# A change to a kernel

A Trainium2 kernel in raw Bass. Each change is traced through the code before it is run; then its result is given, and at the end why.

## The inputs

From the reference program:

~~~python
kernel_name = 'mk_macaron_d1_jaxref_r8_2db1e5'
~~~

The reference program's inputs, by name, type and shape:

~~~text
L0_attn_x: float32 [2, 1024, 128]
L0_attn_w_in: float32 [128, 128]
L0_attn_b_in: float32 [128]
L0_attn_a: float32 [128]
L0_attn_b: float32 [128]
L0_attn_w_out: float32 [128, 128]
L0_attn_b_out: float32 [128]
L0_ffn_Wqkv: float32 [6, 128, 3072]
L0_ffn_q_scale: float32 [6, 64]
L0_ffn_k_scale: float32 [6, 64]
L0_ffn_Wo: float32 [6, 1024, 128]
L0_ffn_ln_g: float32 [6, 128]
L0_ffn_ln_b: float32 [6, 128]
L0_ffn_W1: float32 [6, 128, 682]
L0_ffn_b1: float32 [6, 682]
L0_ffn_W2: float32 [6, 341, 128]
L0_ffn_b2: float32 [6, 128]
~~~

## The kernel

This version passes the check below. Parts that the changes do not touch are left out, as marked.

~~~python
from contextlib import ExitStack
import numpy as np
import concourse.bass as bass
from concourse import mybir
F32 = mybir.dt.float32
BF16 = mybir.dt.bfloat16
I32 = mybir.dt.int32
ALU = mybir.AluOpType
ACT = mybir.ActivationFunctionType
AX = mybir.AxisListType.X
P = 128
DEPTH, HEADS, DH, WIN = 6, 16, 64, 32
BATCH, SEQ = 2, 1024
INNER = HEADS * DH
PAIRS = HEADS // 2
POS = SEQ // P
TILES = BATCH * POS
LAYERS = 2 * DEPTH
N = DEPTH * TILES
T = LAYERS * TILES
SLOTS = BATCH * (POS + 1)
FH = P * 4 * 2 // 3
FC = (FH + 2) // 3
QK_SCALE = 8.0
NEG = -1.0e30
RAW_G = DEPTH * 6
RAW_B, RAW_C = RAW_G + DEPTH, RAW_G + 2 * DEPTH
RAW = RAW_C + 3
NORM_EPS2 = 1e-24
RSQ_A, RSQ_B, RSQ_C = 1.87616674, -1.25120934, 0.37504339
L_X, L_QKV, L_S, L_SM, L_AV, L_WO, L_F, L_F2 = 0, 1, 2, 3, 4, 4, 5, 6
M_X, M_NORM, M_T, M_IN, M_OUT, M_Z = 7, 8, 9, 10, 11, 12
FRONT = 6
UNROLL = 2
MID, MID_END = N - TILES + M_X - 1, N + M_Z
PREPARE = 3
X_NEXT = 4
GROUPS = ((0, 1), (1, X_NEXT), (X_NEXT, 10), (10, TILES))
OUT = T - TILES + L_F2 + 1
def macaron(nc, x_in, w_in, b_in, a_in, b_gain, w_out, b_out, w_qkv, q_scale, k_scale, w_o,
            ln_g, ln_b, w_1, b_1, w_2, b_2, c_rope, c_mask, c_ident, out):
    with ExitStack() as ctx:
        def sb(name, shape, dt=F32):
            return ctx.enter_context(nc.sbuf_tensor(name, [P] + shape, dt))
        def sem(name):
            return ctx.enter_context(nc.semaphore(name))
        Z = sb("Z", [SLOTS * P])
        rot = sb("rot", [2 * INNER])
        swp = sb("swp", [2 * INNER])
        xb = sb("xb", [TILES, P])
# ... lines 51 to 55 left out
        oT = sb("oT", [PAIRS, P])
# ... lines 57 to 61 left out
        rope = sb("rope", [4 * POS * DH])
        scl = sb("scl", [DEPTH + 1, 4, DH])
        w1 = sb("w1", [DEPTH * 2 * FH])
        w2 = sb("w2", [DEPTH * 3 * P])
        b1c = sb("b1c", [DEPTH * 2 * 3])
        mask = sb("mask", [2 * 512], BF16)
        idf = sb("idf", [P])
        idb = sb("idb", [P], BF16)
# ... lines 70 to 75 left out
        hT = sb("hT", [3, P])
# ... lines 77 to 92 left out
        raw = sb("raw", [P])
        rawT = sb("rawT", [RAW])
# ... lines 95 to 99 left out
        mx_t = sb("mx_t", [P])
        mbh = sb("mbh", [P])
        ys = sb("ys", [2, P])
        winT = sb("winT", [P])
        woutT = sb("woutT", [P])
        boB = sb("boB", [P])
        proj = ctx.enter_context(nc.psum_tensor("proj", [P, 2, 512], F32))
        sps = ctx.enter_context(nc.psum_tensor("sps", [P, 2, 512], F32))
        tps = ctx.enter_context(nc.psum_tensor("tps", [P, PAIRS, P], F32))
        ops = ctx.enter_context(nc.psum_tensor("ops", [P, 2, 512], F32))
        d_id = sem("d_id")
        d_x = [sem(f"d_x{n}") for n in range(3)]
        d_tab = [sem(f"d_tab{n}") for n in range(2)]
        d_mask = sem("d_mask")
        d_raw, d_mlp, d_late = sem("d_raw"), sem("d_mlp"), sem("d_late")
# ... lines 115 to 120 left out
        s_idb, s_mask = sem("s_idb"), sem("s_mask")
        c_rawp, c_raw = sem("c_rawp"), sem("c_raw")
# ... lines 123 to 128 left out
        m_xT, m_bh, m_y, m_bo = [sem(n) for n in ("m_xT", "m_bh", "m_y", "m_bo")]
        m_x2, m_st2, m_ag2, m_ve2, m_rs2, m_z = [sem(n) for n in ("m_x2", "m_st2", "m_ag2", "m_ve2", "m_rs2", "m_z")]
# ... lines 131 to 135 left out
        p_O, p_wo, p_xnT, p_f2 = [sem(n) for n in ("p_O", "p_wo", "p_xnT", "p_f2")]
        a_xT, a_qT, a_kT, a_pT, a_oT = [sem(n) for n in ("a_xT", "a_qT", "a_kT", "a_pT", "a_oT")]
        a_sq = [sem(f"a_sq{c}") for c in range(4)]
        a_v = [sem(f"a_v{c}") for c in range(2)]
        a_car = sem("a_car")
# ... lines 141 to 144 left out
        v_rs = sem("v_rs")
        v_mx, v_sub, v_sum, v_rec = [sem(n) for n in ("v_mx", "v_sub", "v_sum", "v_rec")]
        v_z1, v_h, v_z = [sem(n) for n in ("v_z1", "v_h", "v_z")]
        g_add, g_nm = [[sem(f"{n}{g}") for g in range(2)] for n in ("g_add", "g_nm")]
        g_tab0, g_tab, g_rstd, g_nrm = sem("g_tab0"), sem("g_tab"), sem("g_rstd"), sem("g_nrm")
        RS_STEPS = 12
        block = ctx.enter_context(nc.Block())
        class Step:
            def __init__(self, eng, reg, s, memo, ffn=None):
                self.eng, self.reg, self.s, self.memo, self.ffn = eng, reg, s, memo, ffn
            def on(self, lag):
                return self.reg is not None or 0 <= self.s - lag < T
            def mid(self, lag):
                if self.reg is not None or not 0 <= self.s - lag - (N - TILES) < TILES:
                    return None
                return self.s - lag - (N - TILES)
            def wait_mid(self, sm, lag):
                if self.reg is None:
                    t = min(self.s - lag - (N - TILES), TILES - 1)
                    if t >= 0:
                        self.eng.wait_ge(sm, t + 1)
            def val(self, key, f):
                if key not in self.memo:
                    self.memo[key] = self.eng.snap(f())
                return self.memo[key]
            def tile(self, lag):
                if self.reg is None:
                    return self.s - lag
                return self.reg + (self.s - lag)
            def parity(self, lag):
                return (self.s - lag) % 2
            def wait(self, sm, lag, per=1, base=0):
                if self.reg is None:
                    u = min(self.s - lag, T - 1)
                    if u < 0:
                        return
                    self.eng.wait_ge(sm, (u + 1) * per + base)
                elif per == 1:
                    self.eng.wait_ge(sm, self.count(lag, base))
                else:
                    c = (self.s - lag + 1) * per + base
                    self.eng.wait_ge(sm, self.val(("w", per, c), lambda: self.reg * per + c))
            def count(self, lag, base=0):
                c = self.s - lag + 1 + base
                return self.val(("w", c), lambda: self.reg + c)
            def wait_pair(self, sms, lag, per):
                if self.reg is None:
                    u = min(self.s - lag, T - 1)
                    if u >= 0:
                        self.eng.wait_ge(sms[u % 2], (u // 2 + 1) * per)
                else:
                    c = (self.s - lag) // 2 * per + per
                    self.eng.wait_ge(sms[(self.s - lag) % 2],
                                     self.val(("w", per // 2, c), lambda: self.reg * (per // 2) + c))
            def wait_even(self, sm, lag):
                if self.reg is None:
                    u = self.s - lag
                    if u >= 0:
                        self.eng.wait_ge(sm, u // 2 + 1)
                else:
                    c = (self.s - lag) // 2 + 1
                    self.eng.wait_ge(sm, self.val(("even", c), lambda: self.reg // 2 + c))
            def wait_within(self, sm, lag, per, n):
                c = (self.s - lag) * per + n
                if self.reg is None:
                    self.eng.wait_ge(sm, c)
                else:
                    self.eng.wait_ge(sm, self.val(("w", per, c), lambda: self.reg * per + c))
            def off(self, name, lag, f):
                if self.reg is None:
                    return f(self.tile(lag))
                return self.val((name, self.s - lag), lambda: f(self.tile(lag)))
            def slot(self, lag, back=0, part=0):
                return self.off(("slot", back, part), lag,
                                lambda u: (u % TILES + (u // POS) % 2 + 1 - back) * P + part)
            def layer(self, lag, width):
                return self.off(("layer", width), lag, lambda u: ((u // TILES) % DEPTH) * width)
            def layer_parity(self, lag, width):
                return self.off(("lp", width), lag, lambda u: ((u // TILES) % 2) * width)
        def unrolled(eng, step, first, end, between=None):
            for s in range(first, end):
                step(Step(eng, None, s, {}))
                if between is not None:
                    between(s)
        def looped(eng, step, first, end, layer=None):
            odd = first % 2
            assert (end - first) % UNROLL == 0
            with eng.Fori(first - odd, end - odd, UNROLL) as i:
                memo = {}
                for j in range(UNROLL):
                    step(Step(eng, i, odd + j, memo, layer))
        def pipeline(eng, step, between=None, mid_end=MID_END, end=T, last=T + L_F2):
            unrolled(eng, step, 0, FRONT, between)
            looped(eng, step, FRONT, MID)
            unrolled(eng, step, MID, mid_end)
            looped(eng, step, mid_end, end)
            unrolled(eng, step, end, last)
# ... lines 242 to 254 left out
        def heads(ap):
            return ap.rearrange("p (h d) -> p h d", d=DH)
        def halves(ap):
            return ap.rearrange("p (h a d) -> p h a d", a=2, d=DH // 2)
        def tiles3(ap):
            return ap.rearrange("p (t d) -> p t d", d=P)
        CHUNKS = PAIRS
        WQ = 3 * INNER // CHUNKS
        Q_CHUNKS = -(-2 * INNER // WQ)
        FIRST_Q, FIRST_O = CHUNKS - Q_CHUNKS + 1, 1
        W_Q, W_O = L_S, L_WO
# ... lines 266 to 280 left out
        late_consts = [(boB[:, :], b_out.partition_broadcast(P)),
                       (w2[FH - 2 * FC:FH - 2 * FC + 1, :].rearrange("p (l c n) -> p l c n", l=DEPTH, c=3)[:, :, 2, :],
                        b_2.rearrange("(a l) n -> a l n", a=1))]
# ... lines 284 to 290 left out
            def load_q(layer, at_q, at):
                sp.dma_start(wq[:, :, :].rearrange("p a n -> p (a n)")[:, at_q],
                             w_qkv[layer].rearrange("a p n -> p (a n)")[:, at]).then_inc(d_wq, 16)
            def load_o(layer, at_o, rows):
                sp.dma_start(wo[:, at_o], w_o[layer].rearrange("a p n -> (a p) n")[rows]).then_inc(d_wo, 16)
# ... lines 296 to 330 left out
            def shift(k, lag, dst, sm):
                hf, cut = P // 2, P - 16
                new, tail, left = k.slot(lag), k.slot(lag, 0, hf), k.slot(lag, 1, hf)
                sp.dma_start(dst[:, 0:hf], Z[:, bass.ds(new, hf)]).then_inc(sm, 16)
                sp.dma_start(dst[1:cut + 1, hf:P], Z[0:cut, bass.ds(tail, hf)]).then_inc(sm, 16)
                sp.dma_start(dst[cut + 1:P, hf:P], Z[cut:P - 1, bass.ds(tail, hf)]).then_inc(sm, 16)
                sp.dma_start(dst[0:1, hf:P], Z[P - 1:P, bass.ds(left, hf)]).then_inc(sm, 16)
            def load_x(n, ts):
                sp.dma_start(xb[:, ts, :], x_tiles[:, ts, :]).then_inc(d_x[n], 16)
            load_x(0, slice(0, 1))
            load_x(1, slice(1, X_NEXT))
            def between(s):
                if s == 0:
                    load_q(slice(0, 1), slice(INNER, 2 * INNER), slice(INNER, 2 * INNER))
                    for c in range(FIRST_Q - 1):
                        w = INNER // (FIRST_Q - 1)
                        at = slice(2 * INNER + c * w, 2 * INNER + (c + 1) * w)
                        if c == 0:
                            sp.wait_ge(d_wq, 16)
                        load_q(slice(0, 1), at, at)
                elif s == 1:
                    for dst, src in raws:
                        sp.dma_start(dst, src).then_inc(d_raw, 16)
                    sp.dma_start(wo[:, 0:PAIRS * P].rearrange("p (c n) -> p c n", n=P),
                                 w_o[0].rearrange("(c p) n -> p c n", p=P)).then_inc(d_wo, 16)
                    for dst, src in mlp_consts:
                        sp.dma_start(dst, src).then_inc(d_mlp, 16)
                elif s == 2:
                    for dst, src in late_consts:
                        sp.dma_start(dst, src).then_inc(d_late, 16)
# ... lines 361 to 391 left out
        def _(pe):
            mm, tr = nc.tensor.matmul, nc.tensor.transpose
            def weights(k, lag, sm, chunks):
                n = chunks - CHUNKS + (FIRST_Q if sm is d_wq else FIRST_O)
                if k.reg is None:
                    pe.wait_ge(sm, ((k.tile(lag) // TILES) * CHUNKS + n) * 16)
                else:
                    pe.wait_ge(sm, k.off(("weights", n), lag, lambda u: ((u // TILES) * CHUNKS + n) * 16))
            wq2 = wq[:, :, :].rearrange("p a n -> p (a n)")
            def project(k, c):
                w = k.layer_parity(L_QKV, 3 * INNER)
                mm(proj[:, c % 2, :], xsT[:, k.parity(L_QKV), :],
                   wq2[:, bass.ds(w + c * 512, 512)], start=True, stop=True).then_inc(p_qkv[c], 1)
            def values(k, c):
                w = k.layer_parity(L_S, 3 * INNER)
                mm(proj[:, c, :], xsT[:, k.parity(L_S), :], wq2[:, bass.ds(w + (4 + c) * 512, 512)],
                   start=True, stop=True).then_inc(p_v[c], 1)
            def transpose_rot(g, done):
                for p in range(PAIRS):
                    last = tr(tps[:, p, :], rot[:, g * INNER + p * P:g * INNER + (p + 1) * P], idf[:, :])
                last.then_inc(done, 1)
            def hidden(k, a):
                at = (k.ffn if k.reg is not None else (k.s - L_F) // TILES % DEPTH) * 2 * FH
                for c in range(3):
                    rows = min(FC, FH - c * FC)
                    last = mm(proj[0:rows, a, c * P:(c + 1) * P],
                              w1[:, at + a * FH + c * FC:at + a * FH + c * FC + rows],
                              xnT[:, :], start=True, stop=True, skip_group_check=True)
                last.then_inc(p_f[a], 1)
            def scores(k):
                first = k.off("first", L_S, lambda u: ((POS - 1 - u % POS) // (POS - 1)) * 512)
                par = k.parity(L_S)
                for ty in range(2):
                    m = mask[:, bass.ds(first, 512)] if ty == 0 else mask[:, 0:512]
                    mm(sps[:, ty, :], idb[:, :], m, start=True, stop=False, skip_group_check=True)
                for p in range(PAIRS):
                    for g in range(2):
                        for hp, ty in ((0, 0), (1, 1), (0, 1), (1, 0)):
                            w = 2 * ty + g
                            at = par * P + w * WIN
                            rows = slice(hp * DH, (hp + 1) * DH)
                            to = g * 64 + hp * WIN
                            last = mm(sps[to:to + WIN, ty, p * 64:p * 64 + 64], qT[rows, p, w * WIN:(w + 1) * WIN],
                                      kT[rows, p, at:at + 2 * WIN], start=False, stop=True, skip_group_check=True)
                last.then_inc(p_S, 1)
# ... lines 437 to 450 left out
            def step(k):
                if k.on(L_QKV):
                    if k.reg is None and k.s == L_QKV:
                        pe.wait_ge(d_wq0, 16)
                    else:
                        weights(k, L_QKV, d_wq, Q_CHUNKS)
                    k.wait(a_xT, L_QKV)
                    for c in (1, 0):
                        k.wait((v_h, a_gelu)[c], L_F + 1)
                        if k.reg is None:
                            k.wait(a_v[c], L_S + 1)
                            k.wait(v_ab[2 + c], L_QKV + 1)
                        project(k, c)
                if k.on(L_AV):
                    k.wait(a_pT, L_AV)
                    if k.reg is None and k.s == L_AV:
                        pe.wait_ge(c_bp, 1)
                    k.wait(d_vb, L_AV, per=32)
                    k.wait(v_z1, L_WO + 1)
                    k.wait(v_z, L_F2 + 1, base=TILES)
                    k.wait_mid(m_bh, M_IN + 1)
                    k.wait_mid(m_x2, M_OUT + 1)
                if k.on(L_S):
                    k.wait(g_nm[0], L_S)
                    k.wait(a_xT, L_X + 1)
                    k.wait(a_xnT, L_F + 1)
                    k.wait_mid(m_xT, M_T + 1)
                    transpose_rot(0, p_qT)
                if k.on(L_AV):
# ... lines 480 to 484 left out
                        k.wait(v_ab[c - 2], L_QKV)
                        project(k, c)
                if k.on(L_S):
                    k.wait(g_nm[1], L_S)
                    k.wait(a_qT, L_S)
                    transpose_rot(1, p_kT)
                if k.on(L_WO):
                    weights(k, L_WO, d_wo, CHUNKS)
                    k.wait(a_oT, L_WO)
                    w = k.layer_parity(L_WO, PAIRS * P)
                    for p in range(PAIRS):
                        last = mm(ops[:, 0, 0:P], oT[:, p, :], wo[:, bass.ds(w + p * P, P)], start=(p == 0),
                                  stop=(p == PAIRS - 1))
                    last.then_inc(p_wo, 1)
                if k.on(L_SM):
                    k.wait(g_nrm, L_SM)
                    k.wait(a_kT, L_S)
                    k.wait(a_xnT, L_F + 1)
                    for p in range(PAIRS):
                        last = tr(tps[:, p, :], prob[:, p, :, :].rearrange("p a b -> p (a b)"), idf[:, :])
                    last.then_inc(p_pT, 1)
                if k.on(L_F2):
                    if k.reg is None and k.s == L_F2:
                        pe.wait_ge(d_late, 16 * len(late_consts))
                    k.wait(v_h, L_F2)
                    k.wait(a_oT, L_AV)
                    if k.mid(M_IN) is not None:
                        k.wait_mid(m_xT, M_IN)
                        mm(ops[:, 1, 0:P], winT[:, :], mx_t[:, :], start=True, stop=True, skip_group_check=True)
                    if k.mid(M_OUT) is not None:
                        k.wait_mid(m_y, M_OUT)
                        mm(ops[:, 1, P:2 * P], ys[:, k.mid(M_OUT) % 2, :], woutT[:, :], start=True, stop=True,
                           skip_group_check=True)
                    at = k.layer(L_F2, 3 * P)
                    for c in range(3):
                        last = mm(ops[:, 1, 3 * P:4 * P], hT[0:FC, c, :], w2[0:FC, bass.ds(at + c * P, P)],
                                  start=(c == 0), stop=(c == 2))
                    last.then_inc(p_f2, 1)
                if k.on(L_S):
                    weights(k, L_S, d_wq, CHUNKS)
                    k.wait(v_ab[3], L_QKV)
                    values(k, 1)
                if k.on(L_F):
                    k.wait(a_xn, L_F)
                    k.wait(a_kT, L_S)
                    k.wait(a_pT, L_SM)
                    tr(tps[:, 0, :], xn[:, :], idf[:, :]).then_inc(p_xnT, 1)
                if k.on(L_S):
                    k.wait(v_ab[2], L_QKV)
                    values(k, 0)
                if k.on(L_X):
                    k.wait(a_kT, L_S)
                    k.wait(a_pT, L_SM)
                    if k.mid(M_T) is not None:
                        k.wait_mid(m_xn, M_T)
                        tr(tps[:, 5, :], mx_n[:, :], idf[:, :])
                    k.wait_pair(d_xs, L_X, 64)
                    tr(tps[:, 4, :], xs[:, k.parity(L_X), :], idf[:, :]).then_inc(p_xT, 1)
                if k.on(L_F):
                    k.wait(a_xnT, L_F)
                    if k.reg is None and k.s in (L_F, L_F + 1):
                        pe.wait_ge(c_w1, 2 if k.s == L_F else DEPTH)
                    for a in (1, 0):
                        k.wait(a_v[a], L_S)
                        hidden(k, a)
                if k.on(L_S):
                    k.wait(v_sub, L_S + 1)
                    k.wait(v_rs, L_QKV, per=RS_STEPS)
                    k.wait(a_qT, L_S)
                    k.wait(a_kT, L_S)
                    if k.parity(L_S) == 0:
                        k.wait_even(a_car, L_S)
                    if k.reg is None and k.s == L_S:
                        pe.wait_ge(s_idb, 1)
                        pe.wait_ge(s_mask, 1)
                    scores(k)
            def between(s):
                if s != PREPARE:
                    return
                pe.wait_ge(d_raw, 16 * len(raws))
                pe.wait_ge(d_mlp, 16 * len(mlp_consts))
                tr(ops[:, 1, 0:RAW], raw[0:RAW, :], idf[0:RAW, 0:RAW])
                tr(ops[:, 1, P:2 * P], winT[:, :], idf[:, :])
                tr(ops[:, 1, 2 * P:3 * P], woutT[:, :], idf[:, :]).then_inc(c_rawp, 1)
                pe.wait_ge(c_raw, 1)
                for n in range(DEPTH):
                    for a in range(2):
                        for c in range(3):
                            rows = min(FC, FH - c * FC)
                            at = 2 * n * FH + a * FH + c * FC
                            to = c * 2 * DEPTH + n * 2 + a
                            last = mm(ops[0:rows, 0, to:to + 1], w1[:, at:at + rows],
                                      rawT[:, RAW_B + n:RAW_B + n + 1], start=True, stop=True, skip_group_check=True)
                last.then_inc(c_bps, 1)
            pe.wait_ge(d_id, 16)
            pe.wait_ge(c_zero, 1)
            pe.wait_ge(c_zero2, 1)
            pipeline_by_layer(pe, step, between)
        @block.scalar
        def _(act):
            fn, cp = nc.scalar.activation, nc.scalar.copy
            def square(k, c):
                k.wait(p_qkv[c], L_QKV)
                fn(sq[:, c * 512:(c + 1) * 512], proj[:, c % 2, :], ACT.Square).then_inc(a_sq[c], 1)
            def values(k, c):
                k.wait(p_v[c], L_S)
                cp(va[:, k.parity(L_S), c * 512:(c + 1) * 512], proj[:, c, :]).then_inc(a_v[c], 1)
            def step(k):
                if k.on(L_QKV):
# ... lines 594 to 631 left out
                if k.on(L_F):
                    k.wait(p_xnT, L_F)
                    k.wait(p_f[0], L_F + 1)
                    cp(xnT[:, :], tps[:, 0, :]).then_inc(a_xnT, 1)
                if k.on(L_S):
                    k.wait(p_O, L_S + 2)
                    k.wait(d_vb, L_S + 1, per=32)
                    values(k, 1)
                    values(k, 0)
                if k.on(L_F):
                    k.wait(p_f[1], L_F)
                    k.wait(v_h, L_F + 1)
                    at = k.layer(L_F, 2)
                    for c in range(3):
# ... lines 646 to 649 left out
                if k.on(L_X):
                    k.wait(p_xT, L_X)
                    k.wait(p_v[0], L_X + 2)
                    cp(xsT[:, k.parity(L_X), :], tps[:, 4, :]).then_inc(a_xT, 1)
                if k.mid(M_T) is not None:
                    k.wait(p_xT, L_X)
                    cp(mx_t[:, :], tps[:, 5, :]).then_inc(m_xT, 1)
            def between(s):
                if s == 0:
                    act.dma_start(prob[:, :, :, :].rearrange("p a b c -> p (a b c)"), c_mask).then_inc(d_mask, 16)
                    act.dma_start(xb[:, X_NEXT:, :], x_tiles[:, X_NEXT:, :]).then_inc(d_x[2], 16)
                    for dst, src in tabs[1]:
                        act.dma_start(dst, src).then_inc(d_tab[1], 16)
                    act.wait_ge(d_id, 16)
                    cp(idb[:, :], idf[:, :]).then_inc(s_idb, 1)
                elif s == 1:
                    act.wait_ge(d_mask, 16)
                    cp(mask[:, :], prob[:, :, :, :].rearrange("p a b c -> p (a b c)")).then_inc(s_mask, 1)
                elif s == PREPARE:
                    act.wait_ge(c_rawp, 1)
                    cp(rawT[:, :], ops[:, 1, 0:RAW])
                    cp(winT[:, :], ops[:, 1, P:2 * P])
                    cp(woutT[:, :], ops[:, 1, 2 * P:3 * P]).then_inc(c_raw, 1)
                    act.wait_ge(c_bps, 1)
                    act.wait_ge(c_raw, 1)
                if s >= PREPARE:
                    for n in range(2 * (s - PREPARE), 2 * (s - PREPARE) + 2):
                        at = w1[:, 2 * n * FH:2 * (n + 1) * FH]
                        fn(at, at, ACT.Copy, scale=rawT[:, RAW_G + n:RAW_G + n + 1]).then_inc(c_w1, 1)
                if s == FRONT - 1:
                    fn(siga[:, :], rawT[:, RAW_C + 1:RAW_C + 2], ACT.Sigmoid).then_inc(c_sig, 1)
            for dst, src in tabs[0]:
                act.dma_start(dst, src).then_inc(d_tab[0], 16)
            act.dma_start(idf[:, :], c_ident).then_inc(d_id, 16)
            act.dma_start(wq[:, 0, 0:INNER], w_qkv[0, :, 0:INNER]).then_inc(d_wq0, 16)
            act.wait_ge(c_zero, 1)
            act.wait_ge(c_zero2, 1)
            pipeline(act, step, between)
        @block.vector
        def _(dve):
            v = nc.vector
            def norm_stats(g):
                rows = range(*GROUPS[g])
                for t in rows:
                    last = v.bn_stats(sto[:, t, :], xb[:, t, :])
                last.then_inc(n_st, 1)
                dve.wait_ge(n_st, g + 1)
                for t in rows:
                    last = v.bn_aggr(mvo[:, t, :], sto[:, t, :])
                last.then_inc(n_ag, 1)
                dve.wait_ge(n_ag, g + 1)
                v.tensor_scalar(rstd[:, rows[0]:rows[-1] + 1], mvo[:, rows[0]:rows[-1] + 1, 1], 1e-5, None,
                                ALU.add).then_inc(n_eps, 1)
            def norm_apply(g):
                dve.wait_ge(n_pow, g + 1)
                for t in range(*GROUPS[g]):
                    v.tensor_scalar(zslot(t), xb[:, t, :], mvo[:, t, 0:1], rstd[:, t:t + 1],
                                    ALU.subtract, ALU.mult).then_inc(v_z, 1)
            xsq, rsq, usq = [sps[:, 0, 2 * HEADS * n:2 * HEADS * (n + 1)] for n in range(3)]
            def rsqrt(k, n):
                def after(m):
                    k.wait_within(v_rs, L_QKV, RS_STEPS, m)
                if n == 1:
                    k.wait(v_red[0], L_QKV)
                    k.wait(v_red[1], L_QKV)
                    v.tensor_scalar(xsq, xsq, NORM_EPS2, None, ALU.max).then_inc(v_rs, 1)
                elif n == 2:
                    after(1)
                    for r in (rg[:, :], rsq):
                        v.tensor_scalar(r.bitcast(I32), xsq.bitcast(I32), -0.5, float(0x5F3759DF),
                                        ALU.mult, ALU.add).then_inc(v_rs, 1)
                elif n == 4:
                    after(3)
                    v.tensor_tensor(rt[:, :], rg[:, :], rsq, ALU.mult).then_inc(v_rs, 1)
                elif n == 5:
                    after(4)
                    for u in (ru[:, :], usq):
                        v.tensor_tensor(u, rt[:, :], xsq, ALU.mult).then_inc(v_rs, 1)
                elif n == 7:
                    after(6)
                    v.scalar_tensor_tensor(out=rt[:, :], in0=ru[:, :], scalar=RSQ_B / RSQ_C, in1=usq,
                                           op0=ALU.add, op1=ALU.mult).then_inc(v_rs, 1)
                elif n == 8:
                    after(7)
                    for r in (rg[:, :], rsq):
                        v.scalar_tensor_tensor(out=r, in0=rt[:, :], scalar=RSQ_A / RSQ_C, in1=rsq,
                                               op0=ALU.add, op1=ALU.mult).then_inc(v_rs, 1)
                elif n == 10:
                    after(9)
                    v.tensor_tensor(rt[:, :], rg[:, :], rsq, ALU.mult).then_inc(v_rs, 1)
                elif n == 11:
                    after(10)
                    v.scalar_tensor_tensor(out=rt[:, :], in0=rt[:, :], scalar=-0.5 * RSQ_C ** 3, in1=xsq,
                                           op0=ALU.mult, op1=ALU.mult).then_inc(v_rs, 1)
                else:
                    after(11)
                    k.wait(g_nm[1], L_QKV + 1)
                    v.scalar_tensor_tensor(out=rn[:, :], in0=rt[:, :], scalar=1.5 * RSQ_C, in1=rsq,
                                           op0=ALU.add, op1=ALU.mult).then_inc(v_rs, 1)
            def rotate(k, c, swapping):
                g = c // 2
                po = k.off("pos", L_QKV, lambda u: (u % POS) * DH + ((u // TILES) % 2) * (4 * POS * DH))
                hd, nh = DH // 2, 512 // DH
                src = proj[:, c % 2, :]
                k.wait(a_sq[c], L_QKV)
                if swapping:
                    k.wait(g_add[g], L_QKV + 1)
                    swapped = bass.AP(src.tensor, src.offset + hd, [list(src.ap[0]), [DH, nh], [-hd, 2], [1, hd]])
                    v.tensor_tensor(halves(swp[:, c * 512:(c + 1) * 512]), swapped,
                                    tab[:, bass.ds(po + (2 * g + 1) * POS * DH, DH)]
                                    .rearrange("p (a d) -> p a d", a=2).unsqueeze(1)
                                    .to_broadcast([P, nh, 2, hd]), ALU.mult)
                else:
                    k.wait((p_qT, p_kT)[g], L_QKV + 1)
                    v.tensor_tensor(heads(rot[:, c * 512:(c + 1) * 512]), heads(src),
                                    tab[:, bass.ds(po + 2 * g * POS * DH, DH)].unsqueeze(1)
                                    .to_broadcast([P, nh, DH]), ALU.mult).then_inc(v_ab[c], 1)
            def zslot(t):
                return Z[:, (t + t // POS + 1) * P:(t + t // POS + 2) * P]
            def middle(k):
                t = k.mid(M_OUT)
                if t is not None:
                    k.wait(p_f2, L_F2)
                    k.wait_mid(m_bo, M_OUT)
                    v.tensor_tensor(xb[:, t, :], xb[:, t, :], ops[:, 1, P:2 * P], ALU.add).then_inc(m_x2, 1)
                t = k.mid(M_IN)
                if t is not None:
                    k.wait(p_f2, L_F2)
                    v.tensor_scalar(mbh[:, :], ops[:, 1, 0:P], rawT[:, RAW_C:RAW_C + 1], rawT[:, RAW_C + 2:RAW_C + 3],
                                    ALU.add, ALU.mult).then_inc(m_bh, 1)
                t = k.mid(M_X)
                if t is not None:
                    k.wait(v_z, L_F2 + 1, base=TILES)
                    v.scalar_tensor_tensor(out=xb[:, t, :], in0=zslot(t), scalar=0.5, in1=xb[:, t, :],
                                           op0=ALU.mult, op1=ALU.add).then_inc(m_x1, 1)
                t = k.mid(M_OUT)
                if t is not None:
                    k.wait_mid(m_x2, M_OUT)
                    v.bn_stats(mst[:, 1, :], xb[:, t, :]).then_inc(m_st2, 1)
                t = k.mid(M_IN)
                if t is not None:
                    k.wait_mid(m_bh, M_IN)
                    v.tensor_tensor_scan(ys[:, t % 2, :], siga[:, :].to_broadcast([P, P]), mbh[:, :],
                                         0.0 if t % POS == 0 else ys[:, 1 - t % 2, P - 1:P],
                                         ALU.mult, ALU.add).then_inc(m_y, 1)
                t = k.mid(M_X)
                if t is not None:
                    k.wait_mid(m_x1, M_X)
                    v.bn_stats(mst[:, 0, :], xb[:, t, :]).then_inc(m_st, 1)
                t = k.mid(M_Z)
                if t is not None:
                    k.wait_mid(m_rs2, M_Z)
                    v.tensor_scalar(zslot(t), xb[:, t, :], mmv[:, 1, 0:1], mrs[:, 1:2],
                                    ALU.subtract, ALU.mult).then_inc(m_z, 1)
                t = k.mid(M_NORM)
                if t is not None:
                    k.wait(p_xT, L_X)
                    k.wait_mid(m_rs, M_NORM)
                    v.tensor_scalar(mx_n[:, :], xb[:, t, :], mmv[:, 0, 0:1], mrs[:, 0:1],
                                    ALU.subtract, ALU.mult).then_inc(m_xn, 1)
                if k.mid(M_OUT) is not None:
                    k.wait_mid(m_st2, M_OUT)
                    k.wait_mid(m_z, M_OUT + 1)
                    v.bn_aggr(mmv[:, 1, :], mst[:, 1, :]).then_inc(m_ag2, 1)
                if k.mid(M_X) is not None:
                    k.wait_mid(m_st, M_X)
                    k.wait_mid(m_xn, M_X + 1)
                    v.bn_aggr(mmv[:, 0, :], mst[:, 0, :]).then_inc(m_ag, 1)
                if k.mid(M_OUT) is not None:
                    k.wait_mid(m_ag2, M_OUT)
                    v.tensor_scalar(mrs[:, 1:2], mmv[:, 1, 1:2], 1e-5, None, ALU.add).then_inc(m_ve2, 1)
                if k.mid(M_X) is not None:
                    k.wait_mid(m_ag, M_X)
                    v.tensor_scalar(mrs[:, 0:1], mmv[:, 0, 1:2], 1e-5, None, ALU.add).then_inc(m_ve, 1)
            def step(k):
# ... lines 825 to 839 left out
                if k.on(L_F):
                    k.wait(v_mv, L_F)
                    v.tensor_scalar(rt2[:, 0:1], mv[:, 1:2], 1e-5, None, ALU.add).then_inc(v_ve, 1)
                if k.on(L_SM):
                    k.wait(a_exp, L_SM)
                    v.tensor_reduce(rs[:, :], prob[:, :, :, :].rearrange("p a t j -> p (a t) j"), AX,
                                    ALU.add).then_inc(v_sum, 1)
                if k.on(L_F):
                    k.wait(g_rstd, L_F)
                    k.wait(a_xn, L_F + 1)
                    v.tensor_scalar(nb[:, 0:1], mv[:, 0:1], rt2[:, 1:2], -1.0, ALU.mult, ALU.mult).then_inc(v_nb, 1)
                if k.on(L_SM):
                    k.wait(v_sum, L_SM)
                    k.wait(g_nrm, L_SM + 1)
                    v.reciprocal(rr[:, :], rs[:, :]).then_inc(v_rec, 1)
                if k.on(L_QKV):
                    k.wait(a_sq[0], L_QKV)
                    k.wait(v_sub, L_S + 1)
                    k.wait(v_rs, L_QKV + 1, per=RS_STEPS)
                    v.tensor_reduce(xsq[:, 0:HEADS], heads(sq[:, 0:INNER]), AX, ALU.add).then_inc(v_red[0], 1)
                    rotate(k, 3, True)
                    k.wait(a_sq[2], L_QKV)
                    v.tensor_reduce(xsq[:, HEADS:2 * HEADS], heads(sq[:, INNER:2 * INNER]), AX, ALU.add).then_inc(v_red[1], 1)
                    rotate(k, 3, False)
                    rsqrt(k, 1)
# ... lines 865 to 868 left out
                if k.on(L_WO):
                    k.wait(p_wo, L_WO)
                    k.wait(a_xn, L_WO + 1)
                    k.wait_pair(d_xs, L_WO - 1, 64)
                    zs = Z[:, bass.ds(k.slot(L_WO), P)]
                    v.tensor_tensor(zs, zs, ops[:, 0, 0:P], ALU.add).then_inc(v_z1, 1)
                if k.on(L_QKV):
                    rsqrt(k, 5)
                    rsqrt(k, 7)
                if k.on(L_F2):
                    if k.reg is None:
                        k.wait(v_z, L_F2 + 1, base=TILES)
                    k.wait(p_f2, L_F2)
                    k.wait(d_xs2, L_F2 - 1, per=64)
                    zs = Z[:, bass.ds(k.slot(L_F2), P)]
                    v.tensor_tensor(zs, zs, ops[:, 1, 3 * P:4 * P], ALU.add).then_inc(v_z, 1)
                if k.on(L_QKV):
                    for n in (8, 10, 11, 12):
                        rsqrt(k, n)
                middle(k)
                if k.on(L_F):
                    k.wait(p_f[0], L_F)
                    k.wait(a_gelu, L_F)
                    k.wait(p_f2, L_F + 1)
                    at = k.layer(L_F, 2)
                    for c in range(3):
                        rows = min(FC, FH - c * FC)
                        last = v.scalar_tensor_tensor(out=hT[0:rows, c, :], in0=proj[0:rows, 0, c * P:(c + 1) * P],
                                                      scalar=b1c[0:rows, bass.ds(at + c * 2 * DEPTH, 1)], in1=fg[0:rows, c, :],
                                                      op0=ALU.add, op1=ALU.mult)
                    last.then_inc(v_h, 1)
                if k.on(L_S):
                    k.wait(p_S, L_S)
# ... lines 902 to 905 left out
                    v.tensor_tensor(prob[:, :, :, :].rearrange("p a t j -> p t a j"), s4,
                                    mx[:, :].rearrange("p (t a) -> p t a", t=2).unsqueeze(3)
                                    .to_broadcast([P, 2, PAIRS, 2 * WIN]), ALU.subtract).then_inc(v_sub, 1)
                if k.on(L_WO):
                    k.wait(d_xs2, L_WO, per=64)
                    v.bn_stats(st[:, :], xs2[:, :]).then_inc(v_bn, 1)
                if k.reg is None and k.on(L_F2) and k.tile(L_F2) >= T - TILES:
                    t = k.tile(L_F2) - (T - TILES)
# ... lines 914 to 923 left out
            def between(s):
                if s == 1:
                    dve.wait_ge(d_x[2], 16)
                    norm_stats(2)
                elif s == 2:
                    norm_apply(2)
                    norm_stats(3)
                elif s == PREPARE:
                    norm_apply(3)
                    dve.wait_ge(c_bps, 1)
                    dve.wait_ge(c_raw, 1)
                    for rows, to in ((FC, slice(0, 4 * DEPTH)), (FH - 2 * FC, slice(4 * DEPTH, 6 * DEPTH))):
                        last = v.tensor_tensor(b1c[0:rows, to], rawT[0:rows, to], ops[0:rows, 0, to], ALU.add)
                    last.then_inc(c_bp, 1)
                    dve.wait_ge(c_bp, 1)
                elif s == FRONT - 1:
                    dve.wait_ge(g_tab0, POS)
                    dve.wait_ge(c_sig, 1)
# ... lines 942 to 944 left out
        def _(pool):
            g_ = nc.gpsimd
            def tables(src, dst, scale):
                g_.tensor_tensor(tab[:, bass.ds(dst, 2 * DH)].rearrange("p (a d) -> p a d", d=DH),
                                 rope[:, bass.ds(src, 2 * DH)].rearrange("p (a d) -> p a d", d=DH),
                                 scl2[:, bass.ds(scale, DH)].unsqueeze(1).to_broadcast([P, 2, DH]),
                                 ALU.mult).then_inc(g_tab, 1)
            def first_tables(t):
                g_.tensor_tensor(tab4[:, :, t, :], rope4[:, :, t, :], scl[:, 0, :, :], ALU.mult).then_inc(g_tab0, 1)
# ... lines 954 to 988 left out
            def outer_pow(g):
                first, end = GROUPS[g]
                pool.wait_ge(n_eps, g + 1)
                part = rstd[:, first:end]
                g_.tensor_tensor(part, part, half[:, 0:end - first], ALU.pow).then_inc(n_pow, 1)
# ... lines 994 to 1015 left out
            def between(s):
                if s in (1, 2):
                    outer_pow(1 + s)
                if s == 1:
                    pool.wait_ge(d_tab[1], 16 * len(tabs[1]))
                    for t in range(2, POS):
                        first_tables(t)
            pipeline(pool, step, between)
_INS = ["L0_attn_x", "L0_attn_w_in", "L0_attn_b_in", "L0_attn_a", "L0_attn_b", "L0_attn_w_out", "L0_attn_b_out",
        "L0_ffn_Wqkv", "L0_ffn_q_scale", "L0_ffn_k_scale", "L0_ffn_Wo", "L0_ffn_ln_g", "L0_ffn_ln_b",
        "L0_ffn_W1", "L0_ffn_b1", "L0_ffn_W2", "L0_ffn_b2"]
def _constants():
# ... lines 1028 to 1035 left out
    scale = np.concatenate([scale, scale], -1)
    sign = np.where(np.arange(DH) < DH // 2, f(-1), f(1))
    cos, sin = np.cos(freqs), np.sin(freqs) * sign
    kinds = np.stack([cos * scale * f(QK_SCALE), sin * scale * f(QK_SCALE), cos / scale, sin / scale])
    rope = kinds.reshape(4, POS, P, DH).transpose(2, 0, 1, 3).reshape(P, 4 * POS * DH).astype(f)
    row = np.arange(P)
    i, g = (row % WIN)[:, None], (row // (2 * WIN))[:, None]
    j = (np.arange(512) % (2 * WIN))[None, :]
    usual = ((j < WIN) & (j >= i)) | ((j >= WIN) & (j - WIN <= i))
    first = np.where(g == 0, usual & (j >= WIN), usual)
    mask = np.concatenate([np.where(m, 0.0, NEG) for m in (usual, first)], 1).astype(f)
    return {"rope": rope, "mask": mask, "ident": np.eye(P, dtype=f)}
def kernel(**inputs):
    import concourse.bacc as _bacc
    from concourse.bass_utils import run_bass_kernel_spmd as _run
    nc = _bacc.Bacc("TRN2", target_bir_lowering=False, num_devices=1)
    arrays, args = {}, []
    for name in _INS:
        a = np.ascontiguousarray(inputs[name])
        arrays[f"in_{name}"] = a
        args.append(nc.dram_tensor(f"in_{name}", a.shape, mybir.dt.from_np(a.dtype), kind="ExternalInput").ap())
    for name, a in _constants().items():
        arrays[f"const_{name}"] = a
        args.append(nc.dram_tensor(f"const_{name}", a.shape, mybir.dt.from_np(a.dtype), kind="ExternalInput").ap())
    out = nc.dram_tensor("out_0", (BATCH, SEQ, P), F32, kind="ExternalOutput").ap()
    macaron(nc, *args, out)
    r = _run(nc, [arrays], core_ids=[0])
    return r.results[0]["out_0"]
~~~

## The check

Each version is built for the chip and then run in the instruction-level simulator with its race detector on. The run must end, and the outputs must be finite and agree with the reference within bounds. A version can fail by a data race, a semaphore race, a deadlock, NaN or inf, wrong values, a read of memory that it has not written, or a refusal by the build. The simulator fills memory that was never written with NaN and refuses most reads of bytes that still belong to an earlier tile. The race detector takes semaphore waits and drains, with what follows from them, as order. Queue order serves between TensorE's matmuls and transposes, except in the row-tile case below; on another engine it does not order a compute instruction's write after an earlier compute instruction's read, whatever the distance. It also counts as data races, when nothing orders them, two engines on one PSUM bank and 32-partition quadrant, reads included; two matmuls from different row tiles of one tiling mode into one bank and quadrant; and two Pool instructions in which different Q7 cores both read or both write the same 16 partitions, the cores being counted from each operand's start partition. A wait on an engine's compute instruction covers its earlier compute instructions. Most reads of SBUF or PSUM bytes last written under another tensor's name are refused, padding included.

## Change 1, to the kernel above

~~~diff
--- before.py
+++ after.py
@@ -38,7 +38,7 @@
 GROUPS = ((0, 1), (1, X_NEXT), (X_NEXT, 10), (10, TILES))
 OUT = T - TILES + L_F2 + 1
 def macaron(nc, x_in, w_in, b_in, a_in, b_gain, w_out, b_out, w_qkv, q_scale, k_scale, w_o,
-            ln_g, ln_b, w_1, b_1, w_2, b_2, c_rope, c_mask, c_ident, out):
+            ln_g, ln_b, w_1, b_1, w_2, b_2, c_rope, c_mask, c_ident, c_spread, out):
     with ExitStack() as ctx:
         def sb(name, shape, dt=F32):
             return ctx.enter_context(nc.sbuf_tensor(name, [P] + shape, dt))
@@ -418,12 +418,14 @@
                               w1[:, at + a * FH + c * FC:at + a * FH + c * FC + rows],
                               xnT[:, :], start=True, stop=True, skip_group_check=True)
                 last.then_inc(p_f[a], 1)
+            def masks(k):
+                first = k.off("first", L_S, lambda u: ((POS - 1 - u % POS) // (POS - 1)) * 512)
+                rows = (slice(0, DH), slice(DH, P))
+                mm(sps[:, 0, :], idb[rows[0], :], mask[rows[0], bass.ds(first, 512)], start=True, stop=False,
+                   skip_group_check=True)
+                mm(sps[:, 1, :], idb[rows[1], :], mask[rows[1], 0:512], start=True, stop=False, skip_group_check=True)
             def scores(k):
-                first = k.off("first", L_S, lambda u: ((POS - 1 - u % POS) // (POS - 1)) * 512)
                 par = k.parity(L_S)
-                for ty in range(2):
-                    m = mask[:, bass.ds(first, 512)] if ty == 0 else mask[:, 0:512]
-                    mm(sps[:, ty, :], idb[:, :], m, start=True, stop=False, skip_group_check=True)
                 for p in range(PAIRS):
                     for g in range(2):
                         for hp, ty in ((0, 0), (1, 1), (0, 1), (1, 0)):
@@ -468,6 +470,7 @@
                     k.wait(d_vb, L_AV, per=32)
                     k.wait(v_z1, L_WO + 1)
                     k.wait(v_z, L_F2 + 1, base=TILES)
+                    k.wait(v_rs, L_QKV + 1, per=RS_STEPS)
                     k.wait_mid(m_bh, M_IN + 1)
                     k.wait_mid(m_x2, M_OUT + 1)
                 if k.on(L_S):
@@ -488,6 +491,23 @@
                     k.wait(g_nm[1], L_S)
                     k.wait(a_qT, L_S)
                     transpose_rot(1, p_kT)
+                if k.on(L_F2):
+                    if k.reg is None and k.s == L_F2:
+                        pe.wait_ge(d_late, 16 * len(late_consts))
+                    k.wait(v_h, L_F2)
+                    k.wait(a_oT, L_AV)
+                    if k.mid(M_IN) is not None:
+                        k.wait_mid(m_xT, M_IN)
+                        mm(ops[:, 0, 2 * P:3 * P], winT[:, :], mx_t[:, :], start=True, stop=True, skip_group_check=True)
+                    if k.mid(M_OUT) is not None:
+                        k.wait_mid(m_y, M_OUT)
+                        mm(ops[:, 0, 3 * P:4 * P], ys[:, k.mid(M_OUT) % 2, :], woutT[:, :], start=True, stop=True,
+                           skip_group_check=True)
+                    at = k.layer(L_F2, 3 * P)
+                    for c in range(3):
+                        last = mm(ops[:, 0, P:2 * P], hT[0:FC, c, :], w2[0:FC, bass.ds(at + c * P, P)],
+                                  start=(c == 0), stop=(c == 2))
+                    last.then_inc(p_f2, 1)
                 if k.on(L_WO):
                     weights(k, L_WO, d_wo, CHUNKS)
                     k.wait(a_oT, L_WO)
@@ -503,27 +523,20 @@
                     for p in range(PAIRS):
                         last = tr(tps[:, p, :], prob[:, p, :, :].rearrange("p a b -> p (a b)"), idf[:, :])
                     last.then_inc(p_pT, 1)
-                if k.on(L_F2):
-                    if k.reg is None and k.s == L_F2:
-                        pe.wait_ge(d_late, 16 * len(late_consts))
-                    k.wait(v_h, L_F2)
-                    k.wait(a_oT, L_AV)
-                    if k.mid(M_IN) is not None:
-                        k.wait_mid(m_xT, M_IN)
-                        mm(ops[:, 1, 0:P], winT[:, :], mx_t[:, :], start=True, stop=True, skip_group_check=True)
-                    if k.mid(M_OUT) is not None:
-                        k.wait_mid(m_y, M_OUT)
-                        mm(ops[:, 1, P:2 * P], ys[:, k.mid(M_OUT) % 2, :], woutT[:, :], start=True, stop=True,
-                           skip_group_check=True)
-                    at = k.layer(L_F2, 3 * P)
-                    for c in range(3):
-                        last = mm(ops[:, 1, 3 * P:4 * P], hT[0:FC, c, :], w2[0:FC, bass.ds(at + c * P, P)],
-                                  start=(c == 0), stop=(c == 2))
-                    last.then_inc(p_f2, 1)
                 if k.on(L_S):
                     weights(k, L_S, d_wq, CHUNKS)
                     k.wait(v_ab[3], L_QKV)
                     values(k, 1)
+                if k.on(L_S):
+                    k.wait(v_sub, L_S + 1)
+                    k.wait(a_qT, L_S)
+                    k.wait(a_kT, L_S)
+                    if k.parity(L_S) == 0:
+                        k.wait_even(a_car, L_S)
+                    if k.reg is None and k.s == L_S:
+                        pe.wait_ge(s_idb, 1)
+                        pe.wait_ge(s_mask, 1)
+                    masks(k)
                 if k.on(L_F):
                     k.wait(a_xn, L_F)
                     k.wait(a_kT, L_S)
@@ -548,15 +561,6 @@
                         k.wait(a_v[a], L_S)
                         hidden(k, a)
                 if k.on(L_S):
-                    k.wait(v_sub, L_S + 1)
-                    k.wait(v_rs, L_QKV, per=RS_STEPS)
-                    k.wait(a_qT, L_S)
-                    k.wait(a_kT, L_S)
-                    if k.parity(L_S) == 0:
-                        k.wait_even(a_car, L_S)
-                    if k.reg is None and k.s == L_S:
-                        pe.wait_ge(s_idb, 1)
-                        pe.wait_ge(s_mask, 1)
                     scores(k)
             def between(s):
                 if s != PREPARE:
@@ -657,13 +661,13 @@
             def between(s):
                 if s == 0:
                     act.dma_start(prob[:, :, :, :].rearrange("p a b c -> p (a b c)"), c_mask).then_inc(d_mask, 16)
+                    act.dma_start(oT[:, 0, :], c_spread).then_inc(d_mask, 16)
                     act.dma_start(xb[:, X_NEXT:, :], x_tiles[:, X_NEXT:, :]).then_inc(d_x[2], 16)
                     for dst, src in tabs[1]:
                         act.dma_start(dst, src).then_inc(d_tab[1], 16)
-                    act.wait_ge(d_id, 16)
-                    cp(idb[:, :], idf[:, :]).then_inc(s_idb, 1)
                 elif s == 1:
-                    act.wait_ge(d_mask, 16)
+                    act.wait_ge(d_mask, 32)
+                    cp(idb[:, :], oT[:, 0, :]).then_inc(s_idb, 1)
                     cp(mask[:, :], prob[:, :, :, :].rearrange("p a b c -> p (a b c)")).then_inc(s_mask, 1)
                 elif s == PREPARE:
                     act.wait_ge(c_rawp, 1)
@@ -705,7 +709,7 @@
                 for t in range(*GROUPS[g]):
                     v.tensor_scalar(zslot(t), xb[:, t, :], mvo[:, t, 0:1], rstd[:, t:t + 1],
                                     ALU.subtract, ALU.mult).then_inc(v_z, 1)
-            xsq, rsq, usq = [sps[:, 0, 2 * HEADS * n:2 * HEADS * (n + 1)] for n in range(3)]
+            xsq, rsq, usq = [ops[:, 1, 2 * HEADS * n:2 * HEADS * (n + 1)] for n in range(3)]
             def rsqrt(k, n):
                 def after(m):
                     k.wait_within(v_rs, L_QKV, RS_STEPS, m)
@@ -769,13 +773,13 @@
             def middle(k):
                 t = k.mid(M_OUT)
                 if t is not None:
-                    k.wait(p_f2, L_F2)
+                    k.wait(p_wo, L_WO)
                     k.wait_mid(m_bo, M_OUT)
-                    v.tensor_tensor(xb[:, t, :], xb[:, t, :], ops[:, 1, P:2 * P], ALU.add).then_inc(m_x2, 1)
+                    v.tensor_tensor(xb[:, t, :], xb[:, t, :], ops[:, 0, 3 * P:4 * P], ALU.add).then_inc(m_x2, 1)
                 t = k.mid(M_IN)
                 if t is not None:
-                    k.wait(p_f2, L_F2)
-                    v.tensor_scalar(mbh[:, :], ops[:, 1, 0:P], rawT[:, RAW_C:RAW_C + 1], rawT[:, RAW_C + 2:RAW_C + 3],
+                    k.wait(p_wo, L_WO)
+                    v.tensor_scalar(mbh[:, :], ops[:, 0, 2 * P:3 * P], rawT[:, RAW_C:RAW_C + 1], rawT[:, RAW_C + 2:RAW_C + 3],
                                     ALU.add, ALU.mult).then_inc(m_bh, 1)
                 t = k.mid(M_X)
                 if t is not None:
@@ -854,7 +858,7 @@
                     v.reciprocal(rr[:, :], rs[:, :]).then_inc(v_rec, 1)
                 if k.on(L_QKV):
                     k.wait(a_sq[0], L_QKV)
-                    k.wait(v_sub, L_S + 1)
+                    k.wait(a_oT, L_AV)
                     k.wait(v_rs, L_QKV + 1, per=RS_STEPS)
                     v.tensor_reduce(xsq[:, 0:HEADS], heads(sq[:, 0:INNER]), AX, ALU.add).then_inc(v_red[0], 1)
                     rotate(k, 3, True)
@@ -879,9 +883,10 @@
                     if k.reg is None:
                         k.wait(v_z, L_F2 + 1, base=TILES)
                     k.wait(p_f2, L_F2)
+                    k.wait(p_wo, L_WO)
                     k.wait(d_xs2, L_F2 - 1, per=64)
                     zs = Z[:, bass.ds(k.slot(L_F2), P)]
-                    v.tensor_tensor(zs, zs, ops[:, 1, 3 * P:4 * P], ALU.add).then_inc(v_z, 1)
+                    v.tensor_tensor(zs, zs, ops[:, 0, P:2 * P], ALU.add).then_inc(v_z, 1)
                 if k.on(L_QKV):
                     for n in (8, 10, 11, 12):
                         rsqrt(k, n)
@@ -1039,12 +1044,13 @@
     kinds = np.stack([cos * scale * f(QK_SCALE), sin * scale * f(QK_SCALE), cos / scale, sin / scale])
     rope = kinds.reshape(4, POS, P, DH).transpose(2, 0, 1, 3).reshape(P, 4 * POS * DH).astype(f)
     row = np.arange(P)
-    i, g = (row % WIN)[:, None], (row // (2 * WIN))[:, None]
+    i, g, low = (row % WIN)[:, None], (row % (2 * WIN) // WIN)[:, None], (row < 2 * WIN)[:, None]
     j = (np.arange(512) % (2 * WIN))[None, :]
     usual = ((j < WIN) & (j >= i)) | ((j >= WIN) & (j - WIN <= i))
-    first = np.where(g == 0, usual & (j >= WIN), usual)
+    first = np.where((g == 0) & low, usual & (j >= WIN), usual)
     mask = np.concatenate([np.where(m, 0.0, NEG) for m in (usual, first)], 1).astype(f)
-    return {"rope": rope, "mask": mask, "ident": np.eye(P, dtype=f)}
+    spread = ((i == i.T) & (g == (row // (2 * WIN))[None, :])).astype(f)
+    return {"rope": rope, "mask": mask, "ident": np.eye(P, dtype=f), "spread": spread}
 def kernel(**inputs):
     import concourse.bacc as _bacc
     from concourse.bass_utils import run_bass_kernel_spmd as _run
~~~

### Trace

1. The hunks, in order.
- `macaron` gains the argument `c_spread`.
- PE: `masks(k)` is split from `scores(k)`. It has two K=64 matmuls, `idb[0:64]` into `sps` bank 0 and `idb[64:128]` into `sps` bank 1.
- PE, L_AV: adds `k.wait(v_rs, L_QKV + 1, per=RS_STEPS)`.
- PE: the L_F2 block moves ahead of L_WO. Its outputs go from `ops[:, 1]` to `ops[:, 0]`: F2 to P:2P, M_IN to 2P:3P, M_OUT to 3P:4P.
- PE: the mask block with `v_sub`, `a_qT`, `a_kT`, `a_car`, `s_idb`, `s_mask` moves ahead of L_F. The old `k.wait(v_rs, L_QKV, per=RS_STEPS)` is dropped.
- ACT: DMA of `c_spread` into `oT[:, 0, :]`, `d_mask` to 32, `idb` copied from `oT`, the `d_id` wait dropped.
- DVE: `xsq, rsq, usq` move from `sps[:, 0]` to `ops[:, 1]`, columns 0 to 95. `middle` and the Z add read `ops[:, 0]` behind `p_wo`. The first reduce waits `a_oT` at L_AV instead of `v_sub`.
- Constants: `first` limited to low rows, new `spread`.

2. Are the mask values the same? `spread[r, m]` is 1 where r%32 == m%32 and (r%64)//32 == m//64. For a half of 64 rows, output m picks the mask row with i = m%32 and g = m//64, which is the old row's pair. Bank 0 takes rows 0-63, where `low` holds, so `first` applies. Bank 1 takes rows 64-127 of `mask[..., 0:512]`, the usual mask. The values match. The dictionary order rope, mask, ident, spread matches `c_rope, c_mask, c_ident, c_spread`.

3. Is `idb` ready? `oT[:, 0, :]` is filled by a DMA on `d_mask`; both DMAs of that semaphore are awaited together by `act.wait_ge(d_mask, 32)`, so only the full total passes. The copy then increments `s_idb`, and PE waits it at s=2. ACT's later write of `oT` (L_AV, first at s=4) comes after PE products that follow PE's `s_idb` wait. ACT reads `idf` nowhere else in the printed lines, so the dropped `d_id` wait closes there.

4. Do masks and scores collide as row tiles? The mask of bank 0 uses rows 0-63; scores with hp=1, ty=0 use rows 64-127 into bank 0, quadrants 1 and 3. From s=5 on, `tr(tps[:, 0, :], xn...)` follows the masks, ACT waits `p_xnT`, and PE waits `a_xnT` at L_F before `scores`, so the masks are covered. At s=2, 3, 4, L_F is off and no wait lies between. The mask tile is 64 rows by 128 columns and the score tile 64 by 32, with 128-row matmuls in between, so the tiling mode differs. The check names row tiles of one mode; this place stays slightly open.

5. Ops bank 0 in the steady state. F2 writes P:2P after `k.wait(a_oT, L_AV)`; WO then writes 0:P. WO's `start` clears bits of the bank but not data, as the Trainium skill's PSUM page states, and F2's group has ended. DVE reads F2 and the mid products behind `p_wo`, a later PE instruction. The next writes, in attention, wait `v_z1`, `v_z`, `m_bh`, `m_x2`. At the tail, s=T+4, L_AV is off; F2 waits `v_h` of tile T-2, made at DVE step T+3 after that step's Z adds. That closes the tail.

6. Ops bank 1 in the steady state. At step s DVE's first write of `xsq` waits `a_oT` of tile s-4, after ACT has emptied the attention output. PE's next L_AV waits `v_rs` of tile s-1 up to all 12 steps. From s=4 on both directions are guarded. (The attention body is left out; its `ops` use is taken from `a_oT` only.)

7. The other users of `ops[:, 1]`: PE's `between(PREPARE)`, run after step 3:
`tr(ops[:, 1, 0:RAW], raw[0:RAW, :], ...)`, then columns P:2P and 2P:3P. RAW = 36+12+3 = 51. So columns 0 to 50 of bank 1 are written, which are all of `xsq` (0-31) and part of `rsq` (32-63). Is DVE finished there?

8. DVE at step 3 has L_QKV on with tile 2. `k.wait(a_oT, L_AV)` has u = -1 and returns at once. DVE writes `xsq` by two reduces, then runs `rsqrt(k, 1)` through `rsqrt(k, 12)`, the last reading `rsq` in `ops[:, 1]`. `v_rs` reaches 36 at its end.

9. Which PE wait covers that before the transposes? PE's waits at step 3:
- L_QKV: `a_xT` tile 2; `v_ab[2 + c]` at tile 1.
- L_AV: off at s=3, since 3-4 is negative; the new `v_rs` wait is inside this block and does not run.
- L_S (tile 1): `g_nm[0]`, `g_nm[1]` of tile 1.
- `v_ab[0..3]` of tile 2. `v_ab[3]` is incremented by `rotate(k, 3, False)`, before `rsqrt(k, 1)`. The placing of the other rotations is partly left out, but all of `rsqrt` 5, 7, 8, 10, 11 and 12 comes in later printed lines.
- masks: `v_sub` tile 0, `a_qT`, `a_kT` tile 1; parity is 1, so no `a_car`.
- L_X: `d_xs` tile 3, whose Z slot is in group 1 and precedes step 3.
- L_F, L_WO, L_F2: off.
- `between`: `d_raw`, `d_mlp`, DMAs that SP issues at its s=1.
In the earlier code `k.wait(v_rs, L_QKV, per=RS_STEPS)` before `scores` demanded 36 at this point; it is the removed wait.

10. Can DVE be forced ahead in another way? DVE's own waits `c_bps` and `c_raw` stand in its `between(3)`, after its step 3, and order DVE after PE only for step 4. The last `rsqrt` reads of tile 2, for example `in1=rsq` in n=12 and `in1=xsq` in n=11, therefore have no path to PE's `tr(ops[:, 1, 0:RAW], ...)`. The bytes overlap, and the winT and woutT transposes touch the same bank and quadrants. The Trainium skill's PSUM page says TensorE and VectorE on one bank and quadrant must be kept apart by semaphore. The finding: an unordered pair at s=3.

11. ACT's `cp(rawT[:, :], ops[:, 1, 0:RAW])` shares the problem: it waits `c_rawp` only, while DVE may still hold bank 1. Wrong `xsq` or `rawT` values could follow, but the detector meets the unordered accesses first.

12. Weighing: the `ops[:, 1]` overlap between DVE's `rsqrt` of tile 2 and PE's PREPARE transposes has no ordering wait in the printed lines and does not depend on the schedule. The row-tile question of step 4 is only possible, and of the same class. The forecast is a failure by a data race on PSUM, in `ops` bank 1 at step 3.

Verdict before the run: it fails with a data race (chance of passing: 6 in 100).

### Result

The version failed with a data race.

~~~text
PsumBankConflict: PSUM bank conflict (core 0): PE WRITE(ops) and the earlier DVE READ(ops) both use PSUM bank 7, partitions 0-31, and nothing orders them: the earlier instruction is DVE instruction #118 and engine PE is only synchronized with DVE instructions through #109.
Prior Instruction I-18495 : DVE TensorScalarPtr wait:S[g_nm1]>=2 out=[dt.float32@rn_set:[[32, 128], [1, 32]]] in=[dt.float32@rt_set:[[32, 128], [1, 32]], 0.5625650849999999, dt.float32@ops_set+544:[[1024, 128], [1, 32]]] op0=AluOpType.add reverse0=False op1=AluOpType.mult reverse1=False apply_transpose=False is_tensor_scalar_addr=False is_scalar_tensor_tensor=True is_tensor_tensor_scan=False negate_second_output=False  update:S[v_rs]++1
Current Instruction I-1609 :  PE Matmult wait:S[d_mlp]>=48 out=[dt.float32@ops_set+512:[[1024, 128], [1, 51]]] in=[dt.float32@idf_set:[[128, 51], [1, 51]], dt.float32@raw_set:[[128, 51], [1, 128]]] start_tensor_calc=True stop_tensor_calc=True is_transpose=True tile_size=(64, 128) tile_position=(0, 0) 
~~~

## Trying a fix

Steps 9 and 10 found it. The DVE side is `rsqrt(k, 12)`: `g_nm1` >= 2 is tile 2's wait, and `ops_set+544` is `rsq`. The PE side writes 51 columns from `ops_set+512`. DVE is #118; PE knows only #109. PREPARE lacks a wait for `v_rs` at 36.

~~~diff
--- before.py
+++ after.py
@@ -566,4 +566,5 @@
                 if s != PREPARE:
                     return
+                pe.wait_ge(v_rs, PREPARE * RS_STEPS)
                 pe.wait_ge(d_raw, 16 * len(raws))
                 pe.wait_ge(d_mlp, 16 * len(mlp_consts))
~~~

At step 3 DVE has finished tiles 0, 1 and 2 at 12 increments each, so 36 covers every `rsqrt` access before the three transposes, and ACT's copies follow through `c_rawp`. The earlier kernel asked for 36 before `scores` in the same step, so a deadlock is unlikely. Later `v_rs` increments follow `c_raw`. The remaining risk is a fault from step 4 on, hidden until now, in the left-out attention lines or in orders that the dropped waits carried. Chance of passing: 85 in 100.

The patched version passed the check.

The pass confirms that 36 on `v_rs` before the setup transposes removes the reported race and brings no deadlock; it proves nothing for a chip, where the patched version was not run. This cures the fault without excess: `rsqrt(k, 12)` still reads `rsq` in that bank. Given up, at s=3 alone, is overlap of the last `rsqrt` steps with PE's setup. The check asks for no other change.

## Why change 1 failed

The rule is that of the Trainium skill's PSUM page: two engines on one bank and quadrant need a semaphore between them.

Before the change the rsqrt scratch lay in `sps`, away from the setup transposes, and the wait before `scores` also demanded all of tile 2's `v_rs` steps first.

A chip could be harmed: nothing forbids overlap, which that page says raises `PSUM_COLLISION` and corrupts data; columns 0 to 50 of the bank, `xsq` and part of `rsq`, can also be overwritten. Not run.

The trace in hindsight. The forecast was right. Steps 8 to 10 decided it, and they hold.

Step 4 is false in "no wait lies between": at s=2 `k.wait(v_ab[2], L_QKV)` and `k.wait_pair(d_xs, L_X, 64)` do lie there, though neither depends on the masks. Its row-tile doubt is settled for the checker only, since the patched version keeps those matmuls and passed.

Step 11's ACT read of bank 1 stays in the patched version. It is now ordered, because `c_rawp` comes after PE's wait for `v_rs`.

Steps 3, 5 and 6 leaned on left-out attention and `oT` lines; step 9 on the left-out early normalisation. Step 9's list is also incomplete: at s=3 PE waits `a_v` of tile 0 at L_QKV, and L_SM is on, with `g_nrm` and `a_pT` of tile 0. The message shows that no wait of PE reaches #118.

To carry over. When scratch moves to another PSUM bank, check one-off setup code that also uses that bank, and check at that exact step whether a replacement wait inside a lag-guarded block already runs.
